# Reworked opening phase: PE warm-up matmuls, two input chunks normalised on GpSimd, later transposes and new banks for the last lead max steps

A Trainium2 kernel in raw Bass, reviewed for correctness before it was run.

## The reference

~~~python
import numpy as np
import jax
import jax.numpy as jnp
def _softmax(x, axis=-1):
    return jax.nn.softmax(x, axis=axis)
def _gelu(x):
    return jax.nn.gelu(x, approximate=True)
def _silu(x):
    return jax.nn.silu(x)
def _sigmoid(x):
    return jax.nn.sigmoid(x)
def _layernorm(x, axis=-1, eps=1e-05):
    m = jnp.mean(x, axis=axis, keepdims=True)
    v = jnp.var(x, axis=axis, keepdims=True)
    return (x - m) / jnp.sqrt(v + eps)
def _scatter_add(tgt, idx, src, axis=0):
    return tgt.at[idx].add(src)
def _segment_sum(src, seg, n):
    return jax.ops.segment_sum(src, seg, n)
kernel_name = 'mk_sandwich_d1_jaxref_r8_7b3f67'
def setup_inputs(seed: int=0):
    np.random.seed(seed)
    _w = jnp.asarray
    def _L0_attn_setup():
        import jax, jax.numpy as jnp
        import numpy as np
        B, S, D, H, HD = (2, 256, 128, 16, 64)
        key = jax.random.key(seed)
        ks = jax.random.split(key, 5)
        sc = 1.0 / np.sqrt(D)
        return {'x': jax.random.normal(ks[0], (B, S, D), jnp.float32), 'Wq': jax.random.normal(ks[1], (D, H, HD), jnp.float32) * sc, 'bq': jnp.zeros((H, HD), jnp.float32), 'Wk': jax.random.normal(ks[2], (D, H, HD), jnp.float32) * sc, 'bk': jnp.zeros((H, HD), jnp.float32), 'Wv': jax.random.normal(ks[3], (D, H, HD), jnp.float32) * sc, 'bv': jnp.zeros((H, HD), jnp.float32), 'Wo': jax.random.normal(ks[4], (H, HD, D), jnp.float32) * (1.0 / np.sqrt(H * HD)), 'bo': jnp.zeros((D,), jnp.float32)}
    _L0_attn_in = _L0_attn_setup()
    def _L0_ffn_setup():
        import jax, jax.numpy as jnp
        import numpy as np
        D_MODEL, D_FF, RANK = (128, 512, 32)
        B, S = (4, 512)
        key = jax.random.key(seed)
        ks = jax.random.split(key, 7)
        return {'x': jax.random.normal(ks[0], (B, S, D_MODEL), dtype=jnp.float32), 'U1': jax.random.normal(ks[1], (D_MODEL, RANK), dtype=jnp.float32) * 0.02, 'V1': jax.random.normal(ks[2], (RANK, D_FF), dtype=jnp.float32) * 0.02, 'b1': jnp.zeros((D_FF,), dtype=jnp.float32), 'U2': jax.random.normal(ks[3], (D_FF, RANK), dtype=jnp.float32) * 0.02, 'V2': jax.random.normal(ks[4], (RANK, D_MODEL), dtype=jnp.float32) * 0.02, 'b2': jnp.zeros((D_MODEL,), dtype=jnp.float32)}
    _L0_ffn_in = _L0_ffn_setup()
    _d = {'L0_attn_x': _L0_attn_in['x'], 'L0_attn_Wq': _L0_attn_in['Wq'], 'L0_attn_bq': _L0_attn_in['bq'], 'L0_attn_Wk': _L0_attn_in['Wk'], 'L0_attn_bk': _L0_attn_in['bk'], 'L0_attn_Wv': _L0_attn_in['Wv'], 'L0_attn_bv': _L0_attn_in['bv'], 'L0_attn_Wo': _L0_attn_in['Wo'], 'L0_attn_bo': _L0_attn_in['bo'], 'L0_ffn_U1': _L0_ffn_in['U1'], 'L0_ffn_V1': _L0_ffn_in['V1'], 'L0_ffn_b1': _L0_ffn_in['b1'], 'L0_ffn_U2': _L0_ffn_in['U2'], 'L0_ffn_V2': _L0_ffn_in['V2'], 'L0_ffn_b2': _L0_ffn_in['b2']}
    _x0 = _d['L0_attn_x']
    _d['L0_attn_x'] = jax.random.normal(jax.random.fold_in(jax.random.key(seed), 1), (2, 2048, 128), dtype=_x0.dtype)
    del _x0
    return _d
def reference(L0_attn_x, L0_attn_Wq, L0_attn_bq, L0_attn_Wk, L0_attn_bk, L0_attn_Wv, L0_attn_bv, L0_attn_Wo, L0_attn_bo, L0_ffn_U1, L0_ffn_V1, L0_ffn_b1, L0_ffn_U2, L0_ffn_V2, L0_ffn_b2):
    def _L0_attn_ref(x, Wq, bq, Wk, bk, Wv, bv, Wo, bo):
        import jax, jax.numpy as jnp
        import numpy as np
        B, S, D, H, HD = (2, 256, 128, 16, 64)
        q = jnp.einsum('bsd,dhk->bshk', x, Wq) + bq
        k = jnp.einsum('bsd,dhk->bshk', x, Wk) + bk
        v = jnp.einsum('bsd,dhk->bshk', x, Wv) + bv
        depth = q.shape[-1]
        q = q / jnp.sqrt(jnp.asarray(depth, q.dtype))
        attn = jnp.einsum('bqhd,bkhd->bhqk', q, k)
        attn = jax.nn.softmax(attn, axis=-1)
        out = jnp.einsum('bhqk,bkhd->bqhd', attn, v)
        return jnp.einsum('bqhd,hdm->bqm', out, Wo) + bo
    def _L0_ffn_ref(x, U1, V1, b1, U2, V2, b2):
        import jax, jax.numpy as jnp
        import numpy as np
        D_MODEL, D_FF, RANK = (128, 512, 32)
        B, S = (4, 512)
        P = jnp.einsum('bsd,dr->bsr', x, U1)
        H = jax.nn.gelu(jnp.einsum('bsr,rf->bsf', P, V1) + b1)
        Q = jnp.einsum('bsf,fr->bsr', H, U2)
        return jnp.einsum('bsr,rd->bsd', Q, V2) + b2
    x = L0_attn_x
    x = x + _layernorm(_L0_attn_ref(_layernorm(x, axis=-1), L0_attn_Wq, L0_attn_bq, L0_attn_Wk, L0_attn_bk, L0_attn_Wv, L0_attn_bv, L0_attn_Wo, L0_attn_bo), axis=-1)
    x = x + _layernorm(_L0_ffn_ref(_layernorm(x, axis=-1), L0_ffn_U1, L0_ffn_V1, L0_ffn_b1, L0_ffn_U2, L0_ffn_V2, L0_ffn_b2), axis=-1)
    return x
_drawn_inputs = setup_inputs
def setup_inputs(seed=0):
    import zlib
    import numpy as np
    out = dict(_drawn_inputs(seed))
    spreads = {'L0_attn_bq': (0.0, 0.269),
     'L0_attn_bk': (0.0, 0.8),
     'L0_attn_bv': (0.0, 0.1),
     'L0_attn_bo': (0.0, 0.1),
     'L0_ffn_b1': (0.0, 0.408),
     'L0_ffn_b2': (0.0, 0.1)}
    factors = {'L0_ffn_U1': 8.0, 'L0_ffn_V1': 8.0, 'L0_ffn_U2': 3.36, 'L0_ffn_V2': 2.795}
    for name, (base, spread) in spreads.items():
        noise = np.random.default_rng([zlib.crc32(name.encode()), seed]).standard_normal(out[name].shape)
        drawn = base * np.exp(spread * noise) if base else spread * noise
        out[name] = jnp.asarray(drawn.astype(out[name].dtype))
    for name, factor in factors.items():
        out[name] = (out[name] * factor).astype(out[name].dtype)
    return out
~~~

## The kernel before

This version passed the check below.

Parts that the change does not touch are left out, as marked.

~~~python
import concourse.bass as bass
from concourse import mybir
from contextlib import ExitStack
F32 = mybir.dt.float32
F32R = mybir.dt.float32r
ALU = mybir.AluOpType
ACT = mybir.ActivationFunctionType
AX = mybir.AxisListType
P = 128
B, S, D = 2, 2048, 128
H, HD = 16, 64
FF, RANK = 512, 32
EPS = 1e-5
PAIRS = H // 2
T = S // P
CH = 512
NC = S // CH
TC = CH // P
SCALE = float(HD) ** -0.5
UNITS = PAIRS * B
CHUNKS = UNITS * NC
STEPS = CHUNKS * T
DOUBLES = STEPS // 2
PER_CHUNK = T // 2
RING = 8
Q_RING = 4
SHARE, GROUP = 192, 4
LAST_SHARE = 384
LEAD = 22
BACK = 2 * P
ADDS = T - 1
K_AT = {(0, 4): 0, (1, 0): 1, (1, 4): 2, (2, 4): 3}
V_AT = {(0, 5): (0, 4), (1, 5): (4, 4), (2, 5): (8, 4), (3, 5): (12, 4)}
MERGE_AT, L_AT, DENOM_OUT_AT, RECIP_AT, NEG_MAX_AT, NORM_AT = 2, 3, 4, 5, 4, 7
Q_AT, M_OUT_AT, M_BACK_AT = 2, 4, 5
PART_AT = {3: 0, 5: 1, 6: 2, 1: -1}
WO_AT = 1
BIAS_AT = 3
COLUMN_CHUNKS = 3
COLUMNS_AT = {8 * (CHUNKS - 2) + 3: CHUNKS - 3, 8 * (CHUNKS - 1) + 1: CHUNKS - 2}
HEADS_AT = {8 * (CHUNKS - 2) + 5: CHUNKS - 3, 8 * (CHUNKS - 1) + 2: CHUNKS - 2}
LAST_PART_AT = {0: -1, 2: 0, 4: 1, 6: 2}
WEIGHTS_AT = 2
FIRST_K_AT = {(0, 6): 0, (1, 0): 1, (1, 4): 2, (2, 4): 3}
FIRST_V_AT = {(0, 5): (0, 4), (1, 5): (4, 4), (2, 5): (8, 4), (3, 5): (12, 4)}
FIRST_Q = Q_RING
NG = B * NC
ST1 = [468, 476, 484, 492, 500, 502, 507]
R1 = [469, 477, 485, 493, 501, 503, 508]
T1 = [470, 478, 486, 494, 502, 503, 508]
X1 = [471, 479, 487, 495, 503, 504, 509]
ST2 = [472, 480, 488, 496, 503, 505, 510]
R2 = [473, 481, 489, 497, 505, 506, 511]
XN = [479, 487, 495, 501, 505, 507]
XT = [480, 488, 496, 502, 507, 509]
P_AT = [487, 495, 500, 503, 508, 510]
LOW = [488, 496, 501, 504, 509, 511]
LATE_T1 = 5
CENTRE_AT = 464
FIN = 4
SPLIT = 3 * RANK
def keys_at(u, c, d):
    at = K_AT if u else FIRST_K_AT
    return (u + 1, at[c, d]) if (c, d) in at and u + 1 < UNITS else None
def keys_in(n):
    return keys_at(n // (PER_CHUNK * NC), n // PER_CHUNK % NC, n % PER_CHUNK) if n >= 0 else None
def values_at(u, c, d):
    at = V_AT if u else FIRST_V_AT
# ... lines 69 to 115 left out
SPARE = spare_banks()
def build(nc, x, Wq, bq, Wk, bk, Wv, bv, Wo, bo, U1, V1, b1, U2, V2, b2, out):
# ... lines 118 to 128 left out
    with ctx:
        def sb(name, shape, dt=F32):
            return ctx.enter_context(nc.sbuf_tensor(name, shape, dt))
# ... lines 132 to 176 left out
        b2r = sb("b2r", [P, D])
        xn = sb("xn", [P, 2, TC, D])
        xnT2 = sb("xnT2", [P, 2, CH])
        q_parts = sb("q_parts", [P, 2, CH])
        m_dram = nc.dram_tensor("m_scratch", (2, 2 * TC, P), F32, kind="Internal").ap()
        denom_dram = nc.dram_tensor("denom_scratch", (2, CH), F32, kind="Internal").ap()
        def psum(name, shape):
            return ctx.enter_context(nc.psum_tensor(name, shape, F32))
        score_ps = [psum(f"score_ps{n}", [P, 2, CH]) for n in range(2)]
        spare_ps = psum("spare_ps", [P, 3, CH])
        o_ps = psum("o_ps", [P, CH])
        bank = {"s00": score_ps[0][:, 0, :], "s01": score_ps[0][:, 1, :], "s10": score_ps[1][:, 0, :],
                "s11": score_ps[1][:, 1, :], "r0": spare_ps[:, 0, :], "r1": spare_ps[:, 1, :], "r2": spare_ps[:, 2, :],
                "o": o_ps[:]}
        names = """half_ready ident_ready const_ready x_in0 x_in1 x_in2 x_in3 x_in4 x_in5 x_in6 x_in7 bo_in
            eps_added minus_mean stats_done mv_done rstd_done xn_done
            xnT_ps_ready xnT_done first_copied first_split w_in0 w_in1 k_ps q_ps v_ps k_hi_done key_done diff_done kd_hi_done q_hi_done k_split q_split v_done
            m_out m_dma0 m_dma1 seed_done score_ready exp_done pv_done sum_done part_done merge_done tile_added denom_ps_ready
            denom_copied col_dma recip_done scratch_dma recip_col_done y_half denom_dma o_copied o_norm_done wo_ps_ready y_done max_ready max_done
            neg_max_done neg_rows_done seed2_done bias_in bias_scaled bias_ps bias_done""".split()
        s = {n: ctx.enter_context(nc.semaphore(n)) for n in names}
        x_in = [s[f"x_in{g}"] for g in range(NG)]
        w_in = [s["w_in0"], s["w_in1"]]
        m_dma = [s["m_dma0"], s["m_dma1"]]
        W_DMA_N = 6 * 16
        f_names = """v1_high v1_split f_low f_u1_ps f_u1 f_wst f_wmv f_wc f_ep1 f_nm1 f_ep2 f_ep3 ffn_w_in g_in0 g_in1 f_st1 f_mv1 f_rs1 f_t1 f_yn_late f_x1 f_x1_late f_st2 f_mv2
            f_rs2 f_xn f_xT_ps f_xT f_p_ps f_p f_h_ps f_h f_q_ps f_q f_z_ps f_z f_st3 f_mv3 f_rs3 f_zn f_out f_out_late
            out_dma0 out_dma1 out_dma2 out_dma3""".split()
        f = {n: ctx.enter_context(nc.semaphore(n)) for n in f_names}
        g_in = [f["g_in0"], f["g_in1"]]
        out_dma = [f[f"out_dma{j}"] for j in range(4)]
        FFN_W_N = 16 * (3 + 3 + 1 + 1 + FF // P + 1)
        v1_third = v1_split[2 * RANK:SPLIT, :]
        pT = [(kd_lo if g < NC else k_hi)[0:SPLIT, 0, g % NC * CH:(g % NC + 1) * CH] for g in range(NG)]
        pT_low = [(kd_lo if g < NC else k_hi)[RANK:2 * RANK, 0, g % NC * CH:(g % NC + 1) * CH] for g in range(NG)]
        hT = [v_sb[:, 0].rearrange("p t n -> p (t n)").rearrange("p (f n) -> p f n", f=FF // P),
              xnT[:, 0:S].rearrange("p (f n) -> p f n", f=FF // P)]
        H_BANKS = ["s00", "s01", "s10", "s11"]
# ... lines 215 to 218 left out
        def share(G):
            return LAST_SHARE if G == CHUNKS - 1 else SHARE
        def normalised_x(g):
            if g < NC:
                return first_xn[:, g]
            return xn[:, g - NC] if g < NC + 2 else xnT2[:, g - NC - 2].rearrange("p (t d) -> p t d", t=TC)
        key_flat = key_f32[:].rearrange("p s n -> p (s n)")
        def earlier_keys(c):
            if c == 0:
                return [(BACK, CH, key_flat[:, 0:BACK])]
            if c % 2:
                return [(0, CH, key_flat[:, BACK:BACK + CH])]
            return [(0, BACK, key_flat[:, 2 * CH - BACK:2 * CH]), (BACK, CH, key_flat[:, 0:BACK])]
        def half(h):
            return slice(h * HD, (h + 1) * HD)
        bias_rows = denom[:].rearrange("p h (i m) -> p (h i) m", m=D)
        FIRST_XT_BANK = ["o", "s10"] * 2 + ["o"] * 4
        FIRST_K_BANK = ["s11", "r2"] * 2
        FIRST_Q_BANK = ["r2", "s11", "r2", "r2"]
        FIRST_V_BANK = ["s10", "s11", "s10", "s11"]
        FIRST_V_AFTER = {10: 0, 12: 1, 13: 2, 15: 3}
        FIRST_Q_AFTER = {9: 1, 11: 2, 14: 3}
        FIRST_LATE_X = {13: 4, 15: 5, 17: 6, 18: 7}
        FIRST_MAX_BANKS = [("r0", "r1"), ("s00", "s01")] * (T // 2 + 1) + [("s10", "s11"), ("r0", "r1"), ("o", "r2"), ("r0", "r1")]
        def max_bank(n, h):
            return FIRST_MAX_BANKS[n][h] if n < LEAD else SPARE["max", 2 * n + h]
        def max_step(n):
            qt, kc = n % T // NC, n % NC
            return (n // T, qt, kc) if n >= T else (0, kc, qt)
        class Pe:
            def __init__(self, pe):
                self.pe = pe
                self.user = {}
            def take(self, name, kind, n):
                pe = self.pe
                was, k = self.user.get(name, (None, 0))
                if was == "xnT":
                    pe.wait_ge(s["xnT_done"], k + 1)
                elif was == "K" and k < NC:
                    pe.wait_ge(s["key_done"], k + 1)
                elif was == "Q" and k < FIRST_Q:
                    pe.wait_ge(s["first_copied"], k + 1)
                elif was == "K":
                    pe.wait_ge(s["diff_done"], k + 1)
                elif was == "Q":
# ... lines 264 to 390 left out
            def head_projections(self, G):
                self.pe.wait_ge(s["o_copied"], G + 1)
                ps = [self.take(SPARE[f"Wo{h}", G], "Wo", G) for h in range(2)]
                for t in range(TC):
                    for h in range(2):
                        last = nc.tensor.matmul(ps[h][:, t * D:(t + 1) * D], o_sb[half(h), G % 2, t * P:(t + 1) * P],
                                                w_o[half(h), G // (B * NC) % 2, :], start=True, stop=True)
                last.then_inc(s["wo_ps_ready"], 1)
            def out_projection(self, G):
                self.pe.wait_ge(s["o_norm_done"], G + 1)
                ps = self.take(SPARE["Wo", G], "Wo", G)
                for t in range(TC):
                    for k in range(2):
                        at0 = t * P + k * HD
                        last = nc.tensor.matmul(ps[half(k), t * D:(t + 1) * D], o_sb[:, G % 2, at0:at0 + HD],
                                                w_o[:, G // (B * NC) % 2, :], start=True, stop=True)
                last.then_inc(s["wo_ps_ready"], 1)
            def transpose_x(self, g):
                ps = self.take(FIRST_XT_BANK[g], "xnT", g)
                self.pe.wait_ge(s["xn_done"], TC * (g + 1))
                for t in range(TC):
                    last = nc.tensor.transpose(ps[:, t * P:(t + 1) * P], normalised_x(g)[:, t, :], ident[:])
                last.then_inc(s["xnT_ps_ready"], 1)
            def bias(self):
                self.pe.wait_ge(s["bias_scaled"], 4)
                ps = self.take(SPARE["bias",], "bias", 0)
                for k in range(2):
                    last = nc.tensor.matmul(ps[half(k), 0:D], ones[:], bias_rows[:, 0, :], start=True, stop=True)
                last.then_inc(s["bias_ps"], 1)
            def centre(self):
                self.pe.wait_ge(f["ffn_w_in"], FFN_W_N)
                ps = self.take(SPARE["U",], None, 0)
                for k in range(2):
                    last = nc.tensor.matmul(ps[half(k), 0:SPLIT], ones[:], u1[:], start=True, stop=True)
                last.then_inc(f["f_u1_ps"], 1)
                self.user[SPARE["U",]] = "U", 0
# ... lines 427 to 432 left out
            def low_rank(self, g):
# ... lines 434 to 436 left out
                ps = self.take(SPARE["p", g], "p", g)
                nc.tensor.matmul(ps[0:SPLIT, :], u1[:], xnT2[:, g % 2, :], start=True, stop=True).then_inc(f["f_p_ps"], 1)
            def hidden(self, g):
                if g == 0:
                    self.pe.wait_ge(f["v1_split"], 2)
                self.pe.wait_ge(f["f_low"], g + 1)
                for k in range(FF // P):
                    ps = self.take(H_BANKS[k], "h", g * (FF // P) + k)
                    nc.tensor.matmul(ps, v1_split[:, k * P:(k + 1) * P], pT[g], start=True, stop=True).then_inc(f["f_h_ps"], 1)
            def second_rank(self, g):
                ps = self.take(SPARE["q", g], "q", g)
                for k in range(FF // P):
                    self.pe.wait_ge(f["f_h"], g * (FF // P) + k + 1)
                    last = nc.tensor.matmul(ps[k * RANK:(k + 1) * RANK, :], u2[:, k, :], hT[g % 2][:, k, :], start=True, stop=True)
                last.then_inc(f["f_q_ps"], 1)
            def outputs(self, g):
                if g == 0:
                    self.pe.wait_ge(f["f_wc"], 2)
                self.pe.wait_ge(f["f_q"], g + 1)
                ps = self.take(SPARE["z", g], "z", g)
                for t in range(TC):
                    last = nc.tensor.matmul(ps[:, t * D:(t + 1) * D], q_parts[:, g % 2, t * P:(t + 1) * P], v2[:], start=True, stop=True)
                last.then_inc(f["f_z_ps"], 1)
        def pe_program(pe):
            me = Pe(pe)
            pe.wait_ge(s["const_ready"], 1)
            me.transpose_x(0)
            me.project_k(0, 0, FIRST_K_BANK[0])
            me.project_q(0, FIRST_Q_BANK[0])
            me.transpose_x(1)
            me.max_pair(0)
            me.max_pair(1)
            me.project_k(0, 1, FIRST_K_BANK[1])
            me.max_pair(2)
            me.transpose_x(2)
            me.max_pair(3)
            me.max_pair(4)
            me.project_k(0, 2, FIRST_K_BANK[2])
            me.max_pair(5)
            me.transpose_x(3)
            me.max_pair(6)
            for n in range(7, LEAD):
                me.max_pair(n)
                if n == 8:
                    me.project_k(0, 3, FIRST_K_BANK[3])
                if n in FIRST_Q_AFTER:
                    me.project_q(FIRST_Q_AFTER[n], FIRST_Q_BANK[FIRST_Q_AFTER[n]])
                if n in FIRST_LATE_X:
                    me.transpose_x(FIRST_LATE_X[n])
                if n in FIRST_V_AFTER:
# ... lines 487 to 589 left out
        def act_seed(act, st):
            G = st // T
# ... lines 592 to 613 left out
        def act_denom(act, G):
            act.wait_ge(s["denom_ps_ready"], G + 1)
            if G:
                act.wait_ge(s["col_dma"], 16 * G)
            nc.scalar.activation(denom_4[:], bank[SPARE["L", G]][:, 0:CH // 2], ACT.Copy).then_inc(s["denom_copied"], 1)
        def act_t1(act, g):
            act.wait_ge(f["f_rs1"], g + 1)
            for t in range(TC):
                nc.scalar.activation(y_acc[:, g * TC + t, :], y_acc[:, g * TC + t, :], ACT.Identity,
                                     bias=ln_shift[:, g % 2, t:t + 1], scale=ln_rstd[:, g % 2, t:t + 1]).then_inc(f["f_t1"], 1)
        def act_xn_columns(act, g):
            if g == 0:
# ... lines 626 to 628 left out
            if g >= 2:
                act.wait_ge(f["f_p_ps"], g - 1)
            nc.scalar.activation(xnT2[:, g % 2, :], bank[SPARE["xT", g]], ACT.Copy).then_inc(f["f_xT"], 1)
        def act_low_rank(act, g):
            act.wait_ge(f["f_p_ps"], g + 1)
            act.wait_ge(s["score_ready"], (UNITS - 1) * NC * T)
            nc.scalar.activation(pT[g], bank[SPARE["p", g]][0:SPLIT, :], ACT.Copy).then_inc(f["f_p"], 1)
        def act_hidden(act, g):
            if g < 2:
# ... lines 638 to 640 left out
            for k in range(FF // P):
                act.wait_ge(f["f_h_ps"], g * (FF // P) + k + 1)
                nc.scalar.activation(hT[g % 2][:, k, :], bank[H_BANKS[k]], ACT.Gelu_apprx_tanh, bias=b1c[:, k:k + 1]).then_inc(f["f_h"], 1)
        def act_second_rank(act, g):
            act.wait_ge(f["f_q_ps"], g + 1)
            if g >= 2:
                act.wait_ge(f["f_z_ps"], g - 1)
            nc.scalar.activation(q_parts[:, g % 2, :], bank[SPARE["q", g]], ACT.Copy).then_inc(f["f_q"], 1)
        def act_x(act, g):
            act.wait_ge(s["rstd_done"], g + 1)
            for t in range(TC):
                nc.scalar.activation(normalised_x(g)[:, t, :], y_acc[:, g * TC + t, :], ACT.Identity,
                                     bias=ln_shift[:, g, t:t + 1], scale=ln_rstd[:, g, t:t + 1]).then_inc(s["xn_done"], 1)
        def act_xnT(act, g):
            act.wait_ge(s["xnT_ps_ready"], g + 1)
            ps = bank[FIRST_XT_BANK[g]]
            nc.scalar.activation(xnT[:, g * CH:(g + 1) * CH], ps, ACT.Copy).then_inc(s["xnT_done"], 1)
        def act_copy_q(act, c, name):
            if c >= 2:
                act.wait_ge(s["first_split"], c - 1)
            nc.scalar.activation(q_parts[:, c % 2, :], bank[name], ACT.Identity, bias=b_qk[:, 0, 0:1]).then_inc(s["first_copied"], 1)
        def act_first_keys(act, name):
            act.wait_ge(s["k_ps"], 1)
            nc.scalar.activation(k_hi[:, 0, 0:CH], bank[name], ACT.Identity, bias=b_qk[:, 0, 1:2]).then_inc(s["k_hi_done"], 1)
        def act_first_keys_f32(act, name):
            nc.scalar.activation(key_diff[:, 0:BACK], bank[name][:, 0:BACK], ACT.Identity, bias=b_qk[:, 0, 1:2])
            nc.scalar.activation(key_f32[:, 0, :], bank[name], ACT.Identity, bias=b_qk[:, 0, 1:2]).then_inc(s["key_done"], 1)
        def act_program(act):
            weights(act, 0)
# ... lines 670 to 676 left out
            for c in range(1, NC):
                act_xnT(act, c)
                if c + 1 < NC:
                    act_x(act, c + 1)
                act_k_high(act, 0, c - 1)
                act_k(act, 0, c, FIRST_K_BANK[c])
            act_q(act, 1, FIRST_Q_BANK[1])
            act_copy_q(act, 1, FIRST_Q_BANK[1])
            act_k_high(act, 0, NC - 1)
            act_v(act, 0, 0, TC, FIRST_V_BANK[0])
            act_q(act, 2, FIRST_Q_BANK[2])
            act_copy_q(act, 2, FIRST_Q_BANK[2])
            act_x(act, 4)
            act_v(act, 0, TC, TC, FIRST_V_BANK[1])
            act_xnT(act, 4)
            act_v(act, 0, 2 * TC, TC, FIRST_V_BANK[2])
            act_q(act, 3, FIRST_Q_BANK[3])
            act_copy_q(act, 3, FIRST_Q_BANK[3])
            act_x(act, 5)
            act_xnT(act, 5)
            act_v(act, 0, 3 * TC, TC, FIRST_V_BANK[3])
            act_x(act, 6)
            act_x(act, 7)
            act_xnT(act, 6)
            act_xnT(act, 7)
            act_seed(act, 0)
            act_seed(act, 1)
            for n in range(DOUBLES):
                G, u, c, d = n // PER_CHUNK, n // (PER_CHUNK * NC), n // PER_CHUNK % NC, n % PER_CHUNK
                last = n + 1 < DOUBLES and d == PER_CHUNK - 1
                act_exp(act, 2 * n)
                act_exp(act, 2 * n + 1)
                if last:
                    act_seed(act, 2 * n + 2)
                if values_at(u, c, d):
                    act_v(act, *values_at(u, c, d))
                if keys_at(u, c, d):
                    act_k(act, *keys_at(u, c, d))
# ... lines 715 to 759 left out
        def normalise(dve, tiles, outs, slot, mv_sem, rstd_sem, out_sem, n):
            dve.wait_ge(mv_sem, n + 1)
            dve.wait_ge(rstd_sem, n + 1)
            for t in range(TC):
                nc.vector.tensor_scalar(outs[t], tiles[t], ln_mv[:, slot, t, 0:1], ln_rstd[:, slot, t:t + 1],
                                        ALU.subtract, ALU.mult).then_inc(out_sem, 1)
        def dve_x_statistics(dve, g):
            dve.wait_ge(x_in[g], 16)
            statistics(dve, [y_acc[:, g * TC + t, :] for t in range(TC)], g, s["stats_done"], s["mv_done"], g)
        def dve_bias(dve):
            dve.wait_ge(s["bo_in"], 16)
            dve.wait_ge(s["bias_ps"], 1)
            nc.vector.tensor_tensor(bo_sb[:], bank[SPARE["bias",]][:, 0:D], bo_sb[:], ALU.add).then_inc(s["bias_done"], 1)
        def dve_max(dve, n, h):
            G, qt, kc = max_step(n)
            dve.wait_ge(s["max_ready"], n + 1)
            if n % T == 0 and h == 0 and G >= 2:
                dve.wait_ge(s["neg_max_done"], G - 1)
            nc.vector.reduce_max(max_part[:, G % 2, h, qt, kc:kc + 1], bank[max_bank(n, h)], AX.X).then_inc(s["max_done"], 1)
        def dve_seed(dve, st):
            G = st // T
            dve.wait_ge(s["exp_done"], st - 1)
            dve.wait_ge(m_dma[G % 2], 16 * (G // 2 + 1))
            nc.vector.tensor_scalar(score_ps[st % 2][:], m_all[:], 1.0, None, ALU.mult).then_inc(s["seed2_done"], 1)
        def dve_neg_max(dve, G):
            dve.wait_ge(s["max_done"], 2 * T * (G + 1))
            if G == 0:
                dve.wait_ge(s["const_ready"], 3)
            nc.vector.tensor_reduce(neg_max[:, G % 2, 0:2 * TC], max_part[:, G % 2].rearrange("p h q k -> p (h q) k"), AX.X, ALU.max,
                                    negate=True).then_inc(s["neg_max_done"], 1)
            dve.wait_ge(s["neg_max_done"], G + 1)
            if G >= 2:
# ... lines 792 to 802 left out
        def dve_q(dve, G, name=None):
            ps = bank[name or SPARE["Q", G]]
            dve.wait_ge(s["q_hi_done"], G + 1)
            nc.vector.scalar_tensor_tensor(q_lo[:, G % Q_RING, :], ps, b_qk[:, G // (B * NC) % 2, 0:1],
                                           q_hi[:, G % Q_RING, :].bitcast(F32), ALU.add, ALU.subtract).then_inc(s["q_split"], 1)
        def dve_part(dve, k):
            G = k // (T // GROUP)
# ... lines 810 to 813 left out
            nc.vector.tensor_reduce(part_sum[:, k % (T // GROUP), 0:share(G)],
                                    probs[:, at:at + GROUP, 0, 0:share(G)].rearrange("p r n -> p n r"),
                                    AX.X, ALU.add).then_inc(s["part_done"], 1)
        def dve_merge(dve, G):
            parts = T // GROUP - (G == CHUNKS - 1)
# ... lines 819 to 821 left out
            nc.vector.tensor_reduce(total[:, G % 2, 0, 0:share(G)], part_sum[:, 0:parts, 0:share(G)].rearrange("p g n -> p n g"),
                                    AX.X, ALU.add).then_inc(s["merge_done"], 1)
        def dve_last_tiles(dve):
            G = CHUNKS - 1
            so_far = total[:, G % 2, 0, 0:LAST_SHARE]
            for k in range(GROUP):
                st = STEPS - GROUP + k
                if k == 0:
                    dve.wait_ge(s["merge_done"], CHUNKS)
                else:
                    dve.wait_ge(s["tile_added"], k)
                dve.wait_ge(s["exp_done"], st + 1)
                nc.vector.tensor_tensor(so_far, so_far, probs[:, st % RING, 0, 0:LAST_SHARE], ALU.add).then_inc(s["tile_added"], 1)
        def dve_recip(dve, G):
            dve.wait_ge(s["col_dma"], 16 * (G + 1))
            nc.vector.reciprocal(denom_col[:], denom_col[:]).then_inc(s["recip_done"], 1)
        def norm(eng, G):
            eng.wait_ge(s["denom_dma"], 32 * (G + 1))
            eng.wait_ge(s["o_copied"], G + 1)
            eng.tensor_tensor(o_sb[:, G % 2], o_sb[:, G % 2], denom[:, G % 2], ALU.mult).then_inc(s["o_norm_done"], 1)
        def dve_y(dve, G):
            dve.wait_ge(s["wo_ps_ready"], G + 1)
            g = G // NC % B * NC + G % NC
            part = y_acc[:, g * TC:(g + 1) * TC, :]
            so_far = part
            if G < B * NC:
                dve.wait_ge(s["bias_done"], 1)
                dve.wait_ge(s["xn_done"], TC * (g + 1))
                so_far = bo_sb[:].unsqueeze(1).to_broadcast([P, TC, D])
            nc.vector.tensor_tensor(part, bank[SPARE["Wo", G]].rearrange("p (t n) -> p t n", t=TC), so_far, ALU.add).then_inc(s["y_done"], 1)
        def x1_tile(g):
            return y_acc[:, g * TC:(g + 1) * TC, :]
        def rows_of(tile):
            return [tile[:, t, :] for t in range(TC)]
        def dve_st1(dve, g):
            dve.wait_ge(s["y_done"], (PAIRS * B - B + g // NC) * NC + g % NC + 1)
            if g >= 2:
                dve.wait_ge(f["f_rs1"], g - 1)
            statistics(dve, rows_of(x1_tile(g)), g % 2, f["f_st1"], f["f_mv1"], g)
        def dve_centre(dve):
            dve.wait_ge(f["ffn_w_in"], FFN_W_N)
            dve.wait_ge(f["f_u1_ps"], 1)
            nc.vector.scalar_tensor_tensor(u1[:], bank[SPARE["U",]][:, 0:SPLIT], -1.0 / D, u1[:], ALU.mult, ALU.add).then_inc(f["f_u1"], 1)
        def dve_centre_last(dve):
            weights2 = [v2[:], b2r[:]]
# ... lines 867 to 876 left out
        def dve_x1(dve, g):
            dve.wait_ge(f["f_yn_late"], TC * (g - LATE_T1 + 1))
            dve.wait_ge(g_in[g % 2], 16 * (g // 2 + 1))
            nc.vector.tensor_tensor(x1_tile(g), x1_tile(g), xg[:, g % 2], ALU.add).then_inc(f["f_x1_late"], 1)
        def dve_st2(dve, g):
            if g < NG - 1:
# ... lines 883 to 888 left out
        def dve_xn(dve, g):
            dve.wait_ge(f["f_rs2"], g + 1)
            if g >= 2:
                dve.wait_ge(f["f_xT_ps"], g - 1)
            nc.vector.tensor_tensor(xn[:, g % 2], x1_tile(g), over_rows(ln_rstd[:, 2 + g % 2, :]), ALU.mult).then_inc(f["f_xn"], 1)
        def dve_low(dve, g):
            if g == 0:
# ... lines 896 to 900 left out
        def dve_z(dve, g):
# ... lines 902 to 904 left out
            nc.vector.tensor_tensor(z_tile(g), bank[SPARE["z", g]].rearrange("p (t d) -> p t d", t=TC),
                                    b2r[:].unsqueeze(1).to_broadcast([P, TC, D]), ALU.add).then_inc(f["f_z"], 1)
            dve.wait_ge(f["f_z"], g + 1)
            statistics(dve, rows_of(z_tile(g)), 4 + g, f["f_st3"], f["f_mv3"], g)
        def dve_out(dve, g):
            z = z_tile(g)
            dve.wait_ge(f["f_rs3"], g + 1)
            for t in range(TC):
                nc.vector.scalar_tensor_tensor(z[:, t, :], z[:, t, :], ln_rstd[:, 4 + g, t:t + 1], x1_tile(g)[:, t, :],
                                               ALU.mult, ALU.add).then_inc(f["f_out_late"], 1)
        def dve_columns(dve, G):
            dve.wait_ge(s["denom_ps_ready"], G + 1)
            nc.vector.reciprocal(recip_col[:, G % 2, :], bank[SPARE["L", G]][:, 0:2 * TC]).then_inc(s["denom_copied"], 1)
        def dve_head_y(dve, G):
            dve.wait_ge(s["denom_copied"], G + 1)
# ... lines 920 to 1012 left out
        def pool_add(pool, st):
# ... lines 1014 to 1021 left out
            else:
                pool.wait_ge(s["sum_done"], G * ADDS + kt - 1)
                so_far = others(total[:, G % 2], G)
            nc.gpsimd.tensor_tensor(others(total[:, G % 2], G), so_far, others(probs[:, st % RING], G), ALU.add).then_inc(s["sum_done"], 1)
        def first_diff(pool, c):
            pool.wait_ge(s["key_done"], c + 1)
# ... lines 1028 to 1032 left out
        def first_low_q(pool, G):
            pool.wait_ge(s["first_copied"], G + 1)
            nc.gpsimd.tensor_tensor(q_lo[:, G, :], q_parts[:, G % 2, :], q_hi[:, G, :].bitcast(F32), ALU.subtract).then_inc(s["first_split"], 1)
        def pool_k_low(pool, u, c):
            pool.wait_ge(s["kd_hi_done"], u * NC + c + 1)
            cols = slice(c * CH, (c + 1) * CH)
            nc.gpsimd.tensor_tensor(kd_lo[:, u % B, cols], key_diff[:], kd_hi[:, u % B, cols].bitcast(F32), ALU.subtract).then_inc(s["k_split"], 1)
        def inverse_deviation(pool, slot, mv_ready, added, rstd_ready, n):
            pool.wait_ge(mv_ready, n + 1)
            nc.gpsimd.tensor_scalar(ln_var[:, slot, :], ln_mv[:, slot, :, 1], EPS, None, ALU.add).then_inc(added, 1)
            pool.wait_ge(added, n + 1)
            nc.gpsimd.tensor_tensor(ln_rstd[:, slot, :], ln_var[:, slot, :], minus_half[:], ALU.pow).then_inc(rstd_ready, 1)
        def pool_r1(pool, g):
            slot = g % 2
# ... lines 1047 to 1053 left out
            pool.wait_ge(f["f_mv1"], g + 1)
            nc.gpsimd.tensor_scalar(ln_var[:, slot, :], ln_mv[:, slot, :, 1], EPS, None, ALU.add).then_inc(f["f_ep1"], 1)
            nc.gpsimd.tensor_scalar(ln_shift[:, slot, :], ln_mv[:, slot, :, 0], -1.0, None, ALU.mult).then_inc(f["f_nm1"], 1)
            pool.wait_ge(f["f_ep1"], g + 1)
            nc.gpsimd.tensor_tensor(ln_rstd[:, slot, :], ln_var[:, slot, :], minus_half[:], ALU.pow).then_inc(f["f_nm1"], 1)
            pool.wait_ge(f["f_nm1"], 2 * (g + 1))
            nc.gpsimd.tensor_tensor(ln_shift[:, slot, :], ln_shift[:, slot, :], ln_rstd[:, slot, :], ALU.mult).then_inc(f["f_rs1"], 1)
        def pool_x1(pool, g):
            if g < LATE_T1:
# ... lines 1063 to 1065 left out
            pool.wait_ge(g_in[g % 2], 16 * (g // 2 + 1))
            nc.gpsimd.tensor_tensor(x1_tile(g), x1_tile(g), xg[:, g % 2], ALU.add).then_inc(f["f_x1"], 1)
        def pool_r2(pool, g):
            if g >= 2:
                pool.wait_ge(f["f_xn"], g - 1)
            inverse_deviation(pool, 2 + g % 2, f["f_mv2"], f["f_ep2"], f["f_rs2"], g)
        def pool_r3(pool, g):
            inverse_deviation(pool, 4 + g, f["f_mv3"], f["f_ep3"], f["f_rs3"], g)
        def pool_scale(pool, g):
            pool.wait_ge(f["f_rs3"], g + 1)
            nc.gpsimd.tensor_tensor(z_tile(g), z_tile(g), over_rows(ln_rstd[:, 4 + g, :]), ALU.mult).then_inc(f["f_zn"], 1)
        def pool_out(pool, g):
            pool.wait_ge(f["f_zn"], g + 1)
            nc.gpsimd.tensor_tensor(z_tile(g), z_tile(g), x1_tile(g), ALU.add).then_inc(f["f_out"], 1)
        def pool_bias(pool):
            pool.wait_ge(s["bias_in"], 32)
            nc.gpsimd.tensor_tensor(bias_rows, bias_rows, b_v[:].unsqueeze(2).to_broadcast([P, PAIRS, D]), ALU.mult).then_inc(s["bias_scaled"], 1)
            for k, count in enumerate((4, 2, 1)):
                pool.wait_ge(s["bias_scaled"], k + 1)
                nc.gpsimd.tensor_tensor(bias_rows[:, 0:count, :], bias_rows[:, 0:count, :], bias_rows[:, count:2 * count, :],
                                        ALU.add).then_inc(s["bias_scaled"], 1)
        def pool_program(pool):
            nc.gpsimd.memset(minus_half[:], -0.5).then_inc(s["half_ready"], 1)
            pool.wait_ge(s["half_ready"], 1)
            nc.gpsimd.memset(ident[:], 0.0).then_inc(s["ident_ready"], 1)
            pool.wait_ge(s["ident_ready"], 1)
            nc.gpsimd.affine_select(out=ident[:], in_=ident[:], compare_op=ALU.not_equal, fill=1.0, base=0,
                                    pattern=[[-1, P]], channel_multiplier=1).then_inc(s["const_ready"], 1)
            nc.gpsimd.memset(ones[:], 1.0).then_inc(s["const_ready"], 1)
            nc.gpsimd.memset(neg_max[:], 0.0).then_inc(s["const_ready"], 1)
            def first_rstd(g):
                slot = g
                pool.wait_ge(s["mv_done"], g + 1)
                nc.gpsimd.tensor_scalar(ln_var[:, slot, :], ln_mv[:, slot, :, 1], EPS, None, ALU.add).then_inc(s["eps_added"], 1)
                nc.gpsimd.tensor_scalar(ln_shift[:, slot, :], ln_mv[:, slot, :, 0], -1.0, None, ALU.mult).then_inc(s["minus_mean"], 1)
                pool.wait_ge(s["eps_added"], g + 1)
                nc.gpsimd.tensor_tensor(ln_rstd[:, slot, :], ln_var[:, slot, :], minus_half[:], ALU.pow).then_inc(s["minus_mean"], 1)
                pool.wait_ge(s["minus_mean"], 2 * (g + 1))
                nc.gpsimd.tensor_tensor(ln_shift[:, slot, :], ln_shift[:, slot, :], ln_rstd[:, slot, :], ALU.mult).then_inc(s["rstd_done"], 1)
            for g in range(NC):
                first_rstd(g)
            first_diff(pool, 0)
            first_low_q(pool, 0)
            first_rstd(4)
            for c in range(1, NC):
                pool_k_low(pool, 0, c - 1)
                first_diff(pool, c)
                if c == 2:
                    first_rstd(5)
            first_low_q(pool, 1)
            pool_k_low(pool, 0, NC - 1)
            first_low_q(pool, 2)
            first_rstd(6)
            first_low_q(pool, 3)
            first_rstd(7)
            pool_bias(pool)
            for n in range(DOUBLES):
                G, u, c, d = n // PER_CHUNK, n // (PER_CHUNK * NC), n // PER_CHUNK % NC, n % PER_CHUNK
                if d == NORM_AT and 0 < G <= CHUNKS - COLUMN_CHUNKS:
                    norm(pool, G - 1)
                for g in ffn_at(n, X1):
                    pool_x1(pool, g)
                for g in ffn_at(n, R1):
                    pool_r1(pool, g)
                for g in ffn_at(n, R2):
                    pool_r2(pool, g)
                for st in (2 * n, 2 * n + 1):
                    pool_add(pool, st)
                if keys_in(n - 1):
                    pool_k_low(pool, *keys_in(n - 1))
# ... lines 1136 to 1192 left out
        def sp_ffn_weights(sp):
            thirds = [slice(k * RANK, (k + 1) * RANK) for k in range(3)]
            for k in thirds:
                sp.dma_start(u1[:, k], U1).then_inc(f["ffn_w_in"], 16)
                sp.dma_start(v1_f32[k, :], V1).then_inc(f["ffn_w_in"], 16)
            sp.dma_start(b1c[:], b1.rearrange("(f p) -> p f", p=P), allow_slow_non_contiguous=True).then_inc(f["ffn_w_in"], 16)
            sp.dma_start(u2[:], U2.rearrange("(f p) r -> p f r", p=P)).then_inc(f["ffn_w_in"], 16)
            for k in range(FF // P):
# ... lines 1201 to 1214 left out
        def sp_program(sp):
            for g in range(NG):
                sp.dma_start(y_acc[:, g * TC:(g + 1) * TC, :], x_v[:, g * TC:(g + 1) * TC, :]).then_inc(x_in[g], 16)
            sp.dma_start(bo_sb[:], bo.partition_broadcast(P)).then_inc(s["bo_in"], 16)
            sp.dma_start(bias_rows, wo_rows).then_inc(s["bias_in"], 16)
            sp.dma_start(b_v[:], bv_v, allow_slow_non_contiguous=True).then_inc(s["bias_in"], 16)
            sp_m_out(sp, 0)
            sp_m_back(sp, 0)
# ... lines 1223 to 1241 left out
            for j in range(4):
                sp.wait_ge(out_dma[j], 16 * (NG // 4))
        block = ctx.enter_context(nc.Block())
        @block.sync
# ... lines 1246 to 1259 left out
_INS = ['L0_attn_x', 'L0_attn_Wq', 'L0_attn_bq', 'L0_attn_Wk', 'L0_attn_bk', 'L0_attn_Wv', 'L0_attn_bv',
        'L0_attn_Wo', 'L0_attn_bo', 'L0_ffn_U1', 'L0_ffn_V1', 'L0_ffn_b1', 'L0_ffn_U2', 'L0_ffn_V2', 'L0_ffn_b2']
def kernel(**inputs):
# ... lines 1263 to 1268 left out
    for name in _INS:
        a = _np.ascontiguousarray(inputs[name])
        arrays[f"in_{name}"] = a
        args.append(nc.dram_tensor(f"in_{name}", a.shape, _mybir.dt.from_np(a.dtype), kind="ExternalInput").ap())
    x = arrays["in_L0_attn_x"]
    args.append(nc.dram_tensor("block_out", x.shape, _mybir.dt.from_np(x.dtype), kind="ExternalOutput").ap())
# ... lines 1275 to 1277 left out
~~~

## The change

The change shortens the kernel's opening. The tensor engine runs dummy identity matmuls while the first input chunk is being prepared, so its clock is already up when real work arrives. Normalisation of the last two x chunks moves from ScalarE to GpSimd under a new semaphore, `xn_late`. The four late transposes move behind later max steps, and the last two lead max steps take r-banks so that bank `o` is left to those transposes.

~~~diff
--- before.py
+++ after.py
@@ -43,8 +43,9 @@
 WEIGHTS_AT = 2
 FIRST_K_AT = {(0, 6): 0, (1, 0): 1, (1, 4): 2, (2, 4): 3}
 FIRST_V_AT = {(0, 5): (0, 4), (1, 5): (4, 4), (2, 5): (8, 4), (3, 5): (12, 4)}
 FIRST_Q = Q_RING
+WARM, WARM_BESIDE = 14, 8
 NG = B * NC
 ST1 = [468, 476, 484, 492, 500, 502, 507]
 R1 = [469, 477, 485, 493, 501, 503, 508]
 T1 = [470, 478, 486, 494, 502, 503, 508]
@@ -188,9 +189,9 @@
         bank = {"s00": score_ps[0][:, 0, :], "s01": score_ps[0][:, 1, :], "s10": score_ps[1][:, 0, :],
                 "s11": score_ps[1][:, 1, :], "r0": spare_ps[:, 0, :], "r1": spare_ps[:, 1, :], "r2": spare_ps[:, 2, :],
                 "o": o_ps[:]}
         names = """half_ready ident_ready const_ready x_in0 x_in1 x_in2 x_in3 x_in4 x_in5 x_in6 x_in7 bo_in
-            eps_added minus_mean stats_done mv_done rstd_done xn_done
+            eps_added minus_mean stats_done mv_done rstd_done xn_done xn_late
             xnT_ps_ready xnT_done first_copied first_split w_in0 w_in1 k_ps q_ps v_ps k_hi_done key_done diff_done kd_hi_done q_hi_done k_split q_split v_done
             m_out m_dma0 m_dma1 seed_done score_ready exp_done pv_done sum_done part_done merge_done tile_added denom_ps_ready
             denom_copied col_dma recip_done scratch_dma recip_col_done y_half denom_dma o_copied o_norm_done wo_ps_ready y_done max_ready max_done
             neg_max_done neg_rows_done seed2_done bias_in bias_scaled bias_ps bias_done""".split()
@@ -237,15 +238,20 @@
         FIRST_Q_BANK = ["r2", "s11", "r2", "r2"]
         FIRST_V_BANK = ["s10", "s11", "s10", "s11"]
         FIRST_V_AFTER = {10: 0, 12: 1, 13: 2, 15: 3}
         FIRST_Q_AFTER = {9: 1, 11: 2, 14: 3}
-        FIRST_LATE_X = {13: 4, 15: 5, 17: 6, 18: 7}
-        FIRST_MAX_BANKS = [("r0", "r1"), ("s00", "s01")] * (T // 2 + 1) + [("s10", "s11"), ("r0", "r1"), ("o", "r2"), ("r0", "r1")]
+        FIRST_LATE_X = {16: 4, 18: 5, 20: 6, 21: 7}
+        FIRST_MAX_BANKS = [("r0", "r1"), ("s00", "s01")] * (T // 2 + 1) + [("s10", "s11"), ("r0", "r1"), ("r2", "r0"), ("r1", "r2")]
         def max_bank(n, h):
             return FIRST_MAX_BANKS[n][h] if n < LEAD else SPARE["max", 2 * n + h]
         def max_step(n):
             qt, kc = n % T // NC, n % NC
             return (n // T, qt, kc) if n >= T else (0, kc, qt)
+        def x_written(eng, g):
+            if g < NG - 2:
+                eng.wait_ge(s["xn_done"], TC * (g + 1))
+            else:
+                eng.wait_ge(s["xn_late"], TC * (g - NG + 3))
         class Pe:
             def __init__(self, pe):
                 self.pe = pe
                 self.user = {}
@@ -406,9 +412,9 @@
                                                 w_o[:, G // (B * NC) % 2, :], start=True, stop=True)
                 last.then_inc(s["wo_ps_ready"], 1)
             def transpose_x(self, g):
                 ps = self.take(FIRST_XT_BANK[g], "xnT", g)
-                self.pe.wait_ge(s["xn_done"], TC * (g + 1))
+                x_written(self.pe, g)
                 for t in range(TC):
                     last = nc.tensor.transpose(ps[:, t * P:(t + 1) * P], normalised_x(g)[:, t, :], ident[:])
                 last.then_inc(s["xnT_ps_ready"], 1)
             def bias(self):
@@ -459,9 +465,13 @@
                 last.then_inc(f["f_z_ps"], 1)
         def pe_program(pe):
             me = Pe(pe)
             pe.wait_ge(s["const_ready"], 1)
+            for _ in range(WARM):
+                nc.tensor.matmul(bank["r0"][:, 0:P], ident[:], ident[:], start=True, stop=True)
             me.transpose_x(0)
+            for _ in range(WARM_BESIDE):
+                nc.tensor.matmul(bank["r0"][:, 0:P], ident[:], ident[:], start=True, stop=True)
             me.project_k(0, 0, FIRST_K_BANK[0])
             me.project_q(0, FIRST_Q_BANK[0])
             me.transpose_x(1)
             me.max_pair(0)
@@ -694,10 +704,8 @@
             act_copy_q(act, 3, FIRST_Q_BANK[3])
             act_x(act, 5)
             act_xnT(act, 5)
             act_v(act, 0, 3 * TC, TC, FIRST_V_BANK[3])
-            act_x(act, 6)
-            act_x(act, 7)
             act_xnT(act, 6)
             act_xnT(act, 7)
             act_seed(act, 0)
             act_seed(act, 1)
@@ -845,9 +853,9 @@
             part = y_acc[:, g * TC:(g + 1) * TC, :]
             so_far = part
             if G < B * NC:
                 dve.wait_ge(s["bias_done"], 1)
-                dve.wait_ge(s["xn_done"], TC * (g + 1))
+                x_written(dve, g)
                 so_far = bo_sb[:].unsqueeze(1).to_broadcast([P, TC, D])
             nc.vector.tensor_tensor(part, bank[SPARE["Wo", G]].rearrange("p (t n) -> p t n", t=TC), so_far, ALU.add).then_inc(s["y_done"], 1)
         def x1_tile(g):
             return y_acc[:, g * TC:(g + 1) * TC, :]
@@ -1083,8 +1091,13 @@
             for k, count in enumerate((4, 2, 1)):
                 pool.wait_ge(s["bias_scaled"], k + 1)
                 nc.gpsimd.tensor_tensor(bias_rows[:, 0:count, :], bias_rows[:, 0:count, :], bias_rows[:, count:2 * count, :],
                                         ALU.add).then_inc(s["bias_scaled"], 1)
+        def pool_x(pool, g):
+            pool.wait_ge(s["rstd_done"], g + 1)
+            for t in range(TC):
+                nc.gpsimd.tensor_scalar(normalised_x(g)[:, t, :], y_acc[:, g * TC + t, :], ln_rstd[:, g, t:t + 1], ln_shift[:, g, t:t + 1],
+                                        ALU.mult, ALU.add).then_inc(s["xn_late"], 1)
         def pool_program(pool):
             nc.gpsimd.memset(minus_half[:], -0.5).then_inc(s["half_ready"], 1)
             pool.wait_ge(s["half_ready"], 1)
             nc.gpsimd.memset(ident[:], 0.0).then_inc(s["ident_ready"], 1)
@@ -1115,10 +1128,12 @@
             first_low_q(pool, 1)
             pool_k_low(pool, 0, NC - 1)
             first_low_q(pool, 2)
             first_rstd(6)
+            pool_x(pool, 6)
+            first_rstd(7)
+            pool_x(pool, 7)
             first_low_q(pool, 3)
-            first_rstd(7)
             pool_bias(pool)
             for n in range(DOUBLES):
                 G, u, c, d = n // PER_CHUNK, n // (PER_CHUNK * NC), n // PER_CHUNK % NC, n % PER_CHUNK
                 if d == NORM_AT and 0 < G <= CHUNKS - COLUMN_CHUNKS:
~~~

## The check

The check is the build for the chip, then a run in the instruction-level simulator with its race detector on. The run must end, and the outputs must be finite and agree with the reference within bounds. The ways it can end:

A. it passes
B. a data race: two accesses to the same memory (SBUF, PSUM or DRAM) that nothing orders, a PSUM bank conflict among them
C. a semaphore race: a wait that different increments can meet, or an increment or clear that is not ordered with a wait and can change what the wait sees
D. deadlock or hang: instructions wait on each other for ever, whether the build finds the cycle, the simulator stops, or the run times out
E. NaN or inf turns up in an output or on the way
F. wrong values: finite, but they differ from the reference by more than the check allows
G. a read of memory that was never written or still holds another tile's data, or an access out of bounds
H. the build refuses the kernel: no space, an operand or instruction that the hardware rules do not allow, or a check of the builder such as low-precision accumulation
I. the chip stops the program with an error

## The review, before the run

**Warm-up matmuls.** They read `ident` after `const_ready` >= 1, the same wait that already guarded the transposes. They write `bank["r0"][:, 0:P]`, which nothing reads before `max_pair(0)` overwrites it. Both writers are PE, and the Trainium skill's TensorE page says matmuls complete in program order. Safe.

**`pool_x`.**
- `rstd_done` >= g+1 orders the reads of `ln_rstd` and `ln_shift`. It also orders the read of `y_acc`, through `mv_done`.
- Chunks 6 and 7 land in `xnT2[:, 0]` and `xnT2[:, 1]`, which are not used again until the FFN.
- `mult` then `add` gives the same value as the ACT Identity form.

**`xn_late` counts.** GpSimd makes 4 increments per chunk. `x_written` waits for TC*(g-NG+3), which is 4 for g=6 and 8 for g=7. `xn_done` now counts chunks 0 to 5 in order. Both visible waiters, `transpose_x` and `dve_y`, were converted.

**Pool order.** `first_low_q(3)` now follows `pool_x(7)`. `act_copy_q(3)` needs only `first_split` >= 2, which `first_low_q(1)` meets earlier. No cycle there.

**New max banks.** Steps 20 (`r2`,`r0`) and 21 (`r1`,`r2`) reuse banks from Q3 and from steps 19 and 20. `take` is the guard, and DVE drains the maxima in order. Bank `o` ends with xnT 7, a kind `take` handles through `xnT_done`.

**PE order against ACT order.** `FIRST_LATE_X` moved from {13, 15, 17, 18} to {16, 18, 20, 21}. The ACT program kept its sequence: `act_xnT(4)`, V2, Q3, `act_x(5)`, `act_xnT(5)`, V3, `act_xnT(6)`, `act_xnT(7)`.

- **Transpose 4, after step 16.** Before it, PE issues V2 (s10, freed by V0), Q3 (r2, freed by Q2's copy) and V3 (s11, freed by V1). It also issues max steps 14 to 16 on r0/r1 and s00/s01. Every ACT evacuation these need comes before `act_xnT(4)`. ACT stalls there, but progress is possible.
- **Transpose 5, after step 18.** The loop runs `me.max_pair(n)` first and the transpose afterwards.
  - The list `[("r0", "r1"), ("s00", "s01")] * (T // 2 + 1)` has 18 entries, so step 18 uses `("s10", "s11")`.
  - V3 was projected after step 15 into `FIRST_V_BANK[3]`, which is `s11`. So `max_pair(18)` must wait until V3 is evacuated.
  - That evacuation is `act_v(act, 0, 3 * TC, TC, FIRST_V_BANK[3])`, which stands after `act_xnT(act, 5)` in ACT's stream.
  - `act_xnT(5)` waits for `xnT_ps_ready` >= 6. Only five transposes have been issued at that point, because the sixth follows `max_pair(18)` on PE.

This is a closed cycle. PE at step 18 waits for `v_done` from V3. ACT cannot reach V3 until it passes `act_xnT(5)`, and `act_xnT(5)` waits for PE's transpose 5.

The old schedule issued transpose 5 after step 15 and before V3, which matched ACT's order. GpSimd and DVE cannot break the cycle: neither raises `xnT_ps_ready`, and V is copied out by ACT.

The `V` branch of `take` is in omitted lines. The previous version passed the race detector with this same bank reuse, so some wait held step 18 behind ACT's read of `s11` there, and here `take` is the likely guard. Without one, PE would overwrite V3's bank while ACT still had to read it, which would be a race instead.

The place that deserves least trust is `FIRST_LATE_X` entry 18 beside the unchanged position of `act_v(..., 3 * TC, ...)`.

Chances: A 5%, B 4%, C 1%, D 87%, E 0.5%, F 1%, G 0.5%, H 1%, I 0%.

Forecast: D

## The result

The version deadlocked.

~~~text
DeadlockException: Deadlock detected!
simulate(): machine quiescent with 23 timeline(s) still parked — deadlock:
  core 0 I-11640: parked on SemWait { wait: SyncWait { sync_type: semaphore, id: 159, ant_name: Some("max_ready"), wait_mode: sem_ge_imm, wait_value: Some(19), wait_reg: None }, receive_overhead_ns: 7 }
  core 0 I-11642: parked on DeviceAcquire { device: Engine { engine: DVE, component: WAIT_STAGE }, role: OTHER, parts: DeviceParts { mask: 65535, mode: 0 } }
  core 0 I-11644: parked on DeviceAcquire { device: Engine { engine: DVE, component: WAIT_STAGE }, role: OTHER, parts: DeviceParts { mask: 65535, mode: 0 } }
  core 0 I-11646: parked on DeviceAcquire { device: Engine { engine: DVE, component: WAIT_STAGE }, role: OTHER, parts: DeviceParts { mask: 65535, mode: 0 } }
  core 0 I-11648: parked on DeviceAcquire { device: Engine { engine: DVE, component: WAIT_STAGE }, role: OTHER, parts: DeviceParts { mask: 65535, mode: 0 } }
  core 0 I-11650: parked on DeviceAcquire { device: Engine { engine: DVE, component: WAIT_STAGE }, role: OTHER, parts: DeviceParts { mask: 65535, mode: 0 } }
  core 0 I-11652: parked on DeviceAcquire { device: Engine { engine: DVE, component: WAIT_STAGE }, role: OTHER, parts: DeviceParts { mask: 65535, mode: 0 } }
  core 0 I-11654: parked on DeviceAcquire { device: Engine { engine: DVE, component: WAIT_STAGE }, role: OTHER, parts: DeviceParts { mask: 65535, mode: 0 } }
  core 0 I-11656: parked on DeviceAcquire { device: Engine { engine: DVE, component: WAIT_STAGE }, role: OTHER, parts: DeviceParts { mask: 65535, mode: 0 } }
  core 0 I-11664: parked on DeviceAcquire { device: Engine { engine: DVE, component: ISSUE_QUEUE }, role: OTHER, parts: DeviceParts { mask: 65535, mode: 0 } }
  core 0 I-1414: parked on SemWait { wait: SyncWait { sync_type: semaphore, id: 141, ant_name: Some("exp_done"), wait_mode: sem_ge_imm, wait_value: Some(2), wait_reg: None }, receive_overhead_ns: 35 }
  core 0 I-1416: parked on DeviceAcquire { device: Engine { engine: Pool, component: WAIT_STAGE }, role: OTHER, parts: DeviceParts { mask: 65535, mode: 0 } }
  core 0 I-18179: parked on DeviceAcquire { device: Engine { engine: PE, component: WAIT_STAGE }, role: OTHER, parts: DeviceParts { mask: 65535, mode: 0 } }
  core 0 I-18179: parked on SemWait { wait: SyncWait { sync_type: semaphore, id: 135, ant_name: Some("v_done"), wait_mode: sem_ge_imm, wait_value: Some(16), wait_reg: None }, receive_overhead_ns: 29 }
  core 0 I-18180: parked on DeviceAcquire { device: Engine { engine: P
~~~

## The repair

A later version passed the same check. Against the failing version:

~~~diff
--- before.py
+++ after.py
@@ -692,25 +692,25 @@
                 act_k(act, 0, c, FIRST_K_BANK[c])
             act_q(act, 1, FIRST_Q_BANK[1])
             act_copy_q(act, 1, FIRST_Q_BANK[1])
             act_k_high(act, 0, NC - 1)
             act_v(act, 0, 0, TC, FIRST_V_BANK[0])
             act_q(act, 2, FIRST_Q_BANK[2])
             act_copy_q(act, 2, FIRST_Q_BANK[2])
             act_x(act, 4)
             act_v(act, 0, TC, TC, FIRST_V_BANK[1])
-            act_xnT(act, 4)
             act_v(act, 0, 2 * TC, TC, FIRST_V_BANK[2])
             act_q(act, 3, FIRST_Q_BANK[3])
             act_copy_q(act, 3, FIRST_Q_BANK[3])
+            act_v(act, 0, 3 * TC, TC, FIRST_V_BANK[3])
             act_x(act, 5)
+            act_xnT(act, 4)
             act_xnT(act, 5)
-            act_v(act, 0, 3 * TC, TC, FIRST_V_BANK[3])
             act_xnT(act, 6)
             act_xnT(act, 7)
             act_seed(act, 0)
             act_seed(act, 1)
             for n in range(DOUBLES):
                 G, u, c, d = n // PER_CHUNK, n // (PER_CHUNK * NC), n // PER_CHUNK % NC, n % PER_CHUNK
                 last = n + 1 < DOUBLES and d == PER_CHUNK - 1
                 act_exp(act, 2 * n)
                 act_exp(act, 2 * n + 1)
~~~

## Which parts matter

Each of these was run through the same check:

- only the part of the repair at lines 701 to 701 (from `act_xnT(act, 4)`) of the failing version: deadlocked, as before
- only the part of the repair at lines 705 to 707 (from `act_x(act, 5)`) of the failing version: failed with a data race ("RaceCondition: Single-core race (core 0) / WRITE(xnT) without proper synchronization with prior op WRITE(xnT) which is Activation instruction #52, but this WRITE is only synchronized with Activation instructions through #51. / Prior Instruction I-4837 : ACT Activation wait:S[xnT_ps_ready]>=5 out=[dt.float32@xnT_set+2048:[[4096, 128], [1, 512]]] in=[dt.float32@o_ps_set:[[512, 128], [1, 512]], 0, 1, 0] func=ActivationFunctionType.Copy  update:S[xnT_done]++1")

## Why

The fault is a new PE order that ACT's unchanged order contradicts. `FIRST_LATE_X = {16: 4, 18: 5, 20: 6, 21: 7}` moves transpose 5 from step 15 to step 18.

PE runs in this order:
- After step 15 it projects V3 into `s11`, by `FIRST_V_AFTER` and `FIRST_V_BANK`.
- It runs step 16, transpose 4, then step 17.
- It starts `me.max_pair(18)`. The repeated bank list has 2 * 9 = 18 entries, so index 18 is `("s10", "s11")`.
- Only after that pair does the loop reach `me.transpose_x(FIRST_LATE_X[n])` for chunk 5.

ACT runs `act_xnT(act, 4)`, V2, Q3, `act_x(act, 5)`, then `act_xnT(act, 5)`, and only then `act_v(act, 0, 3 * TC, TC, FIRST_V_BANK[3])`.

At step 18 PE needs `s11` back from V3, whose evacuation stands in ACT's stream behind `act_xnT(act, 5)`. That instruction waits for `xnT_ps_ready` >= 6. Transposes 0 to 4 give five increments, and the sixth is behind step 18 on PE. The cycle is closed.

The old table had `15: 5`. The loop tests `FIRST_LATE_X` before `FIRST_V_AFTER`, so transpose 5 was issued before V3. That agreed with ACT.

The message fits.
- PE is parked on `v_done` >= 16. V3 holds tiles 12 to 15, so 16, at one increment a tile, means that all of the first unit's V is evacuated.
- DVE is parked on `max_ready` >= 19, which is `dve_max` for n = 18.
- Pool is parked on `exp_done` >= 2. It has left the opening, `pool_x` included, and waits for exponentials that ACT has not reached.

The repair puts the evacuation of V3 above `act_xnT(act, 5)`. V3's projection needs nothing that ACT does later, so `v_done` can reach 16, step 18 can run, and transpose 5 can follow. This cures the cycle: a dependence is reordered, and no wait is dropped.

The repair also moves `act_xnT(act, 4)` below V3. The code shows that this move is not the cure: with V3 still behind `act_xnT(act, 5)` the cycle stays closed wherever chunk 4 is copied. Neither run of the parts tests the move by itself.
- The part at line 701 alone deletes `act_xnT(act, 4)` and leaves V3 behind `act_xnT(act, 5)`. It deadlocked. The deletion also leaves `xnT_done` one short for transpose 5's `take`, so this run does not separate the two causes.
- The part at lines 705 to 707 alone moves V3 but leaves the old `act_xnT(act, 4)` beside the new one. The race is that duplicate. The prior write waits for `xnT_ps_ready` >= 5 and writes `xnT` from column 2048 = 4 * 512, which is chunk 4 again, with no wait on the first write. It is an effect of splitting the move in two.

In the failing run Pool is past `first_low_q(pool, 3)`, which needs `act_copy_q(act, 3)`, and that stands after `act_xnT(act, 4)` at its old place; so ACT got through it. The old position looks harmless apart from a stall. The smallest repair would be to move only V3 above `act_xnT(act, 5)` (not run).

The repair leaves the warm-up matmuls, `pool_x`, `x_written`, `xn_late`, the new banks of steps 20 and 21, and `FIRST_LATE_X` itself unchanged. The passing version keeps them all, so none of them fails this check beside the corrected ACT order.

Some things are not shown: any ACT line of the message, which is cut off, the `V` branch of `take`, and the bodies of `max_pair` and `act_v`. The wait on `v_done` >= 16 confirms what that branch does; that ACT stands at `act_xnT(act, 5)` is read from the code.

## On a chip

The chip would hang too, most likely ending in a timeout: PE and ACT each wait on a semaphore that only a later instruction in the other's stream raises. This rests on the code's order and on the Trainium skill's "Debugging Trainium Hangs", which names an unsatisfiable set of semaphore waits as a usual cause; no chip run is shown.

## The review in hindsight

The forecast and the cause were both right. The deciding step was to walk PE and ACT side by side after noticing that `FIRST_LATE_X` had moved while "The ACT program kept its sequence". The review then counted the bank list to 18 entries, placed step 18 on `s11`, and found V3's evacuation behind `act_xnT(act, 5)`.

The `V` branch of `take` was not visible. The review took its wait as likely, the earlier version having passed the race detector with the same reuse of `s11`, and the tool's `v_done` >= 16 bears that wait out.

It also judged transpose 4 to be a stall and not a cycle. The failing run supports this: Pool had passed `first_low_q(pool, 3)`, whose `first_copied` >= 4 comes from `act_copy_q(act, 3)`, behind `act_xnT(act, 4)` on ACT.

## What to carry to other kernels

When a change moves work in one engine's stream, write out the other engines' streams beside it, and check that every evacuation the moved work now stands behind comes before the instruction that waits for that work. A bank that is used again adds a hidden edge from the next writer back to the last reader; count the bank table by index to see where that edge falls. Moving a producer later by a few steps is safe only if its consumer does not stand in front of something those steps need. A repair that moves a line must be judged with both halves, since one half alone can drop or duplicate the instruction.
